# ScalarE's share of the tail: the last layer-norm normalisations split into blocks and interleaved with the graph-convolution turns

A Trainium2 kernel in raw Bass, reviewed for correctness before it was run.

## The reference

~~~python
import numpy as np
import jax
import jax.numpy as jnp
def _softmax(x, axis=-1):
    return jax.nn.softmax(x, axis=axis)
def _gelu(x):
    return jax.nn.gelu(x, approximate=True)
def _silu(x):
    return jax.nn.silu(x)
def _sigmoid(x):
    return jax.nn.sigmoid(x)
def _layernorm(x, axis=-1, eps=1e-05):
    m = jnp.mean(x, axis=axis, keepdims=True)
    v = jnp.var(x, axis=axis, keepdims=True)
    return (x - m) / jnp.sqrt(v + eps)
def _scatter_add(tgt, idx, src, axis=0):
    return tgt.at[idx].add(src)
def _segment_sum(src, seg, n):
    return jax.ops.segment_sum(src, seg, n)
kernel_name = 'mk_adj_resnorm_d2_adj_r2_f76ee5'
def setup_inputs(seed: int=0):
    np.random.seed(seed)
    _w = jnp.asarray
    def _rec_inputs():
        import jax
        import jax.numpy as jnp
        _gk = jax.random.key(seed)
        x = 7.22e-05 + 1 * jax.random.normal(jax.random.fold_in(_gk, 1), (16, 512, 128), jnp.float32)
        _w = (1.0 + jnp.arange(512, dtype=jnp.float32)) ** (-0.5)
        _w = _w / _w.mean()
        _pij = jnp.clip(0.015625 * _w[:, None] * _w[None, :], 0.0, 1.0)
        _a = jax.random.uniform(jax.random.fold_in(_gk, 2), (16, 512, 512)) < _pij
        _af = _a.astype(jnp.float32)
        adj = _af
        _nm = jnp.ones((16, 512), dtype=bool)
        nodemask = jnp.where(_nm, 1.0, 0.0).astype(jnp.float32)
        return (x, adj, nodemask)
    x, adj, nodemask = _rec_inputs()
    def _L0_gnn_setup():
        import jax, jax.numpy as jnp
        import numpy as np
        B, N, D, C, L = (64, 256, 128, 128, 5)
        EDGE_P = 0.02
        def _gru_cell(m, h, w_ih, w_hh, b_ih, b_hh):
            gi = m @ w_ih.T + b_ih
            gh = h @ w_hh.T + b_hh
            i_r, i_z, i_n = jnp.split(gi, 3, axis=-1)
            h_r, h_z, h_n = jnp.split(gh, 3, axis=-1)
            r = jax.nn.sigmoid(i_r + h_r)
            z = jax.nn.sigmoid(i_z + h_z)
            n = jnp.tanh(i_n + r * h_n)
            return (1.0 - z) * n + z * h
        key = jax.random.key(seed)
        ks = jax.random.split(key, 8)
        x = jax.random.normal(ks[0], (B, N, D), dtype=jnp.float32)
        adj = (jax.random.uniform(ks[1], (B, N, N)) < EDGE_P).astype(jnp.float32)
        mask = jnp.ones((B, N), dtype=jnp.float32)
        s = 1.0 / np.sqrt(C).astype(np.float32)
        weight = jax.random.uniform(ks[2], (L, C, C), minval=-s, maxval=s, dtype=jnp.float32)
        w_ih = jax.random.uniform(ks[3], (3 * C, C), minval=-s, maxval=s, dtype=jnp.float32)
        w_hh = jax.random.uniform(ks[4], (3 * C, C), minval=-s, maxval=s, dtype=jnp.float32)
        b_ih = jax.random.uniform(ks[5], (3 * C,), minval=-s, maxval=s, dtype=jnp.float32)
        b_hh = jax.random.uniform(ks[6], (3 * C,), minval=-s, maxval=s, dtype=jnp.float32)
        return dict(x=x, adj=adj, mask=mask, weight=weight, w_ih=w_ih, w_hh=w_hh, b_ih=b_ih, b_hh=b_hh)
    _L0_gnn_all = _L0_gnn_setup()
    _L0_gnn_in = {k: v for k, v in _L0_gnn_all.items() if k in ('weight', 'w_ih', 'w_hh', 'b_ih', 'b_hh')}
    del _L0_gnn_all
    def _L1_gnn_setup():
        import jax, jax.numpy as jnp
        import numpy as np
        GROUPS = [list(range(25)), [0, 1, 2, 3, 4, 5, 6, 7, 8], [0, 9, 10, 11, 12, 13, 14], [6, 7, 8, 12, 13, 14], [3, 4, 5, 9, 10, 11]]
        B, N, D_IN, D_HID = (4096, 25, 128, 256)
        def _graph_conv(x, adj, W, b):
            n = adj.shape[-1]
            A = adj + jnp.eye(n, dtype=adj.dtype)
            deg = jnp.sum(A, axis=-1)
            deg_safe = jnp.where(deg == 0, 1.0, deg)
            dinv = jnp.where(deg == 0, 0.0, deg_safe ** (-0.5))
            norm_adj = dinv[:, :, None] * A * dinv[:, None, :]
            support = jnp.einsum('bnd,de->bne', x, W)
            out = jnp.einsum('bnm,bme->bne', norm_adj, support) + b
            return jax.nn.relu(out)
        key = jax.random.key(seed)
        ks = jax.random.split(key, 7)
        s1 = float(np.sqrt(6.0 / (D_IN + D_HID)))
        s2 = float(np.sqrt(6.0 / (D_HID + D_IN)))
        return {'x': jax.random.normal(ks[0], (B, N, D_IN), dtype=jnp.float32), 'adj': jax.random.uniform(ks[1], (B, N, N), dtype=jnp.float32), 'W1': jax.random.uniform(ks[2], (5, D_IN, D_HID), jnp.float32, -s1, s1), 'b1': jnp.zeros((5, D_HID), dtype=jnp.float32), 'W2': jax.random.uniform(ks[3], (5, D_HID, D_IN), jnp.float32, -s2, s2), 'b2': jnp.zeros((5, D_IN), dtype=jnp.float32), 'fusion_w': jnp.ones((5,), dtype=jnp.float32)}
    _L1_gnn_all = _L1_gnn_setup()
    _L1_gnn_in = {k: v for k, v in _L1_gnn_all.items() if k in ('W1', 'b1', 'W2', 'b2', 'fusion_w')}
    del _L1_gnn_all
    return {'x': x, 'adj': adj, 'nodemask': nodemask, 'L0_gnn_weight': _L0_gnn_in['weight'], 'L0_gnn_w_ih': _L0_gnn_in['w_ih'], 'L0_gnn_w_hh': _L0_gnn_in['w_hh'], 'L0_gnn_b_ih': _L0_gnn_in['b_ih'], 'L0_gnn_b_hh': _L0_gnn_in['b_hh'], 'L1_gnn_W1': _L1_gnn_in['W1'], 'L1_gnn_b1': _L1_gnn_in['b1'], 'L1_gnn_W2': _L1_gnn_in['W2'], 'L1_gnn_b2': _L1_gnn_in['b2'], 'L1_gnn_fusion_w': _L1_gnn_in['fusion_w']}
def reference(x, adj, nodemask, L0_gnn_weight, L0_gnn_w_ih, L0_gnn_w_hh, L0_gnn_b_ih, L0_gnn_b_hh, L1_gnn_W1, L1_gnn_b1, L1_gnn_W2, L1_gnn_b2, L1_gnn_fusion_w):
    import jax
    import jax.numpy as jnp
    def _L0_gnn_ref(x, adj, mask, weight, w_ih, w_hh, b_ih, b_hh):
        import jax, jax.numpy as jnp
        import numpy as np
        B, N, D, C, L = (64, 256, 128, 128, 5)
        EDGE_P = 0.02
        def _gru_cell(m, h, w_ih, w_hh, b_ih, b_hh):
            gi = m @ w_ih.T + b_ih
            gh = h @ w_hh.T + b_hh
            i_r, i_z, i_n = jnp.split(gi, 3, axis=-1)
            h_r, h_z, h_n = jnp.split(gh, 3, axis=-1)
            r = jax.nn.sigmoid(i_r + h_r)
            z = jax.nn.sigmoid(i_z + h_z)
            n = jnp.tanh(i_n + r * h_n)
            return (1.0 - z) * n + z * h
        A = (adj != 0).astype(x.dtype)
        h = x
        for l in range(weight.shape[0]):
            m = jnp.einsum('bnd,de->bne', h, weight[l])
            agg = jnp.einsum('bij,bid->bjd', A, m)
            h = _gru_cell(agg, h, w_ih, w_hh, b_ih, b_hh)
        return h * mask[..., None]
    def _L1_gnn_ref(x, adj, W1, b1, W2, b2, fusion_w):
        import jax, jax.numpy as jnp
        import numpy as np
        GROUPS = [list(range(25)), [0, 1, 2, 3, 4, 5, 6, 7, 8], [0, 9, 10, 11, 12, 13, 14], [6, 7, 8, 12, 13, 14], [3, 4, 5, 9, 10, 11]]
        B, N, D_IN, D_HID = (4096, 25, 128, 256)
        def _graph_conv(x, adj, W, b):
            n = adj.shape[-1]
            A = adj + jnp.eye(n, dtype=adj.dtype)
            deg = jnp.sum(A, axis=-1)
            deg_safe = jnp.where(deg == 0, 1.0, deg)
            dinv = jnp.where(deg == 0, 0.0, deg_safe ** (-0.5))
            norm_adj = dinv[:, :, None] * A * dinv[:, None, :]
            support = jnp.einsum('bnd,de->bne', x, W)
            out = jnp.einsum('bnm,bme->bne', norm_adj, support) + b
            return jax.nn.relu(out)
        norm_w = jax.nn.softmax(fusion_w)
        fused = jnp.zeros_like(x)
        for g, idx_list in enumerate(GROUPS):
            idx = jnp.asarray(idx_list)
            x_g = x[:, idx, :]
            adj_g = adj[:, idx][:, :, idx]
            h = _graph_conv(x_g, adj_g, W1[g], b1[g])
            out_g = _graph_conv(h, adj_g, W2[g], b2[g])
            fused = fused.at[:, idx, :].add(norm_w[g] * out_g)
        return fused
    x = _layernorm(x + _L0_gnn_ref(x, adj, nodemask, L0_gnn_weight, L0_gnn_w_ih, L0_gnn_w_hh, L0_gnn_b_ih, L0_gnn_b_hh), axis=-1)
    x = _layernorm(x + _L1_gnn_ref(x, adj, L1_gnn_W1, L1_gnn_b1, L1_gnn_W2, L1_gnn_b2, L1_gnn_fusion_w), axis=-1)
    return x
_drawn_inputs = setup_inputs
def setup_inputs(seed=0):
    import zlib
    import numpy as np
    out = dict(_drawn_inputs(seed))
    spreads = {'L1_gnn_b1': (0.0, 0.8), 'L1_gnn_b2': (0.0, 2.0), 'L1_gnn_fusion_w': (1.0, 0.6)}
    factors = {'L1_gnn_W1': 3.957, 'L1_gnn_W2': 3.175}
    for name, (base, spread) in spreads.items():
        noise = np.random.default_rng([zlib.crc32(name.encode()), seed]).standard_normal(out[name].shape)
        drawn = base * np.exp(spread * noise) if base else spread * noise
        out[name] = jnp.asarray(drawn.astype(out[name].dtype))
    for name, factor in factors.items():
        out[name] = (out[name] * factor).astype(out[name].dtype)
    return out
~~~

## The kernel before

This version passed the check below.

Parts that the change does not touch are left out, as marked.

~~~python
from contextlib import ExitStack
import concourse.bass as bass
from concourse import mybir
ALU = mybir.AluOpType
ACT = mybir.ActivationFunctionType
AX_X = mybir.AxisListType.X
F32 = mybir.dt.float32
F16 = mybir.dt.float16
U32 = mybir.dt.uint32
P = 128
B, N, D = 16, 512, 128
L = 5
NI = N // P
K = B * L
LAST = K - B
GROUPS = [list(range(25)), [0, 1, 2, 3, 4, 5, 6, 7, 8], [0, 9, 10, 11, 12, 13, 14],
          [6, 7, 8, 12, 13, 14], [3, 4, 5, 9, 10, 11]]
G = len(GROUPS)
HID = 256
NH = HID // P
Q = 4
S = P // Q
NC = B // Q
EPS = 1e-5
WARM_UP = 7
WSCALE = 1024.0
UNSCALE = 1.0 / WSCALE
MIDDLE = (14, 62)
SEGMENTS = [0, (1, 13), 13, MIDDLE, 62, 63, 64, 65, 66, 67, 68, 69, 70, (71, 79), 79]
PARTS = [(0, 2), (2, 3), (3, 4)]
JOBS = G * len(PARTS)
PE_END = [("turn", 1), ("step", 80), ("turn", 2), ("step", 81)] + [("turn", t) for t in range(3, JOBS + 3)]
ACT_END = [("turn", 1), ("step", 80), ("turn", 2), ("turn", 3), ("turn", 4), ("turn", 5), ("step", 81), ("turn", 6),
           ("turn", 7), ("step", 82)] + [("turn", t) for t in range(8, JOBS + 2)]
DVE_END = [("step", 80), ("step", 81), ("turn", 3), ("step", 82), ("turn", 4), ("step", 83), ("turn", 5),
           ("turn", 6), ("turn", 7), ("normalise", 78), ("turn", 8), ("stats", 0), ("turn", 9), ("out", 0),
           ("turn", 10), ("normalise", 79)] + [("turn", t) for t in range(11, 14)] + [
    ("stats", 1), ("turn", 14), ("out", 1)] + [
    ("turn", t) for t in range(15, JOBS + 4)] + [("stats", 2), ("out", 2)]
def walk(eng, iteration, before=None):
    for seg in SEGMENTS:
        if isinstance(seg, int):
            if before and seg in before:
                before[seg]()
            iteration(seg, seg)
        else:
            with eng.Fori(seg[0], seg[1] - 3, 4) as k0:
                for j in range(4):
                    iteration(k0 + j, seg[0] + j)
def finish(order, iteration, **parts):
    for what, n in order:
        if what == "step":
            iteration(n, n)
        else:
            parts[what](n)
def job_of(j):
    return (j % G, *PARTS[j // G])
def members_of(g, flat):
    rows = S if max(GROUPS[g]) >= S // 2 else S // 2
    return flat.rearrange("p (x n) -> p x n", n=S)[:, :, 0:rows]
def graph_of(k):
    return k % B if isinstance(k, int) else (k & (B - 1))
def layer_of(k):
    return k // B if isinstance(k, int) else (k >> 4)
def half(k):
    return k // 2 if isinstance(k, int) else (k >> 1)
def quarter(k):
    return k // 4 if isinstance(k, int) else (k >> 2)
def runs_of(members):
    runs = []
    for m in members:
        if runs and runs[-1][-1] == m - 1:
            runs[-1].append(m)
        else:
            runs.append([m])
    return runs
def one(i):
    return slice(i, i + 1) if isinstance(i, int) else bass.ds(i, 1)
def graph_net_kernel(nc, x, adj, nodemask, weight, w_ih, w_hh, b_ih, b_hh, W1, b1, W2, b2, fusion_w, out):
    ctx = ExitStack()
    with ctx:
        def sb(name, shape, dt):
            return ctx.enter_context(nc.sbuf_tensor(name, shape, dt))
        def pb(name, shape):
            return ctx.enter_context(nc.psum_tensor(name, shape, F32))
        def sem(name):
            return ctx.enter_context(nc.semaphore(name))
        A16 = sb("A16", [P, B, NI, N], F16)
        HT = sb("HT", [P, B, 2, N], F16)
        H = sb("H", [P, B, N], F32)
        AS = sb("AS", [P, 2, NI, N], F32)
        XS = sb("XS", [P, 4, NI, D], F32)
        NAT = sb("NAT", [P, 2, 2, NI, D], F16)
        AG = sb("AG", [P, 2, 2, N], F16)
        HF = sb("HF", [P, 2, N], F32)
        Y = sb("Y", [P, 4, NI, D], F32)
        R = sb("R", [P, N], F32)
        Z = sb("Z", [P, N], F32)
        T = sb("T", [P, N], F32)
        NN = sb("NN", [P, N], F32)
        E = sb("E", [P, N], F32)
        WC = sb("WC", [P, L, 2, 3, D], F16)
        WH = sb("WH", [P, 2, 3, D], F16)
        BRZ = sb("BRZ", [P, 2], F32)
        BHN = sb("BHN", [P, 1], F32)
        IDF = sb("IDF", [P, P], F32)
        I32 = sb("I32", [P, S], F32)
        rows_m, rows_i, rows_h, rows_1 = 0, B * NI, B * NI + 3, B * NI + 6
        ROWS = sb("ROWS", [rows_1 + G * NH, P], F32)
        COLS = sb("COLS", [P, rows_1 + G * NH], F32)
        MASK = COLS[:, 0:rows_i].rearrange("p (b i) -> p b i", b=B)
        BI = COLS[:, rows_i:rows_h]
        BH = COLS[:, rows_h:rows_1]
        B1 = COLS[:, rows_1:].rearrange("p (g j) -> p g j", g=G)
        ST = sb("ST", [P, NI, 6], F32)
        MV = sb("MV", [P, 4 + len(PARTS), NI, 2], F32)
        VE = sb("VE", [P, 4 + len(PARTS), NI + 1], F32)
        RS = sb("RS", [P, 4 + len(PARTS), NI + 1], F32)
        NB = sb("NB", [P, 4, NI], F32)
        NHALF = sb("NHALF", [P, G * NC], F32)
        BD = sb("BD", [P, G, NC, Q, S], F32)
        X1 = sb("X1", [P, NC, D], F32)
        CM = sb("CM", [P, G, S], F32)
        CMT = sb("CMT", [P, G, S], F32)
        FW = sb("FW", [P, G], F32)
        FS = sb("FS", [P, 4], F32)
        MS = sb("MS", [P, G], F32)
        DEG = sb("DEG", [P, 3, G * NC], F32)
        DG = [DEG[:, i, :] for i in range(3)]
        scr = A16[:, B - 4:B, :, :].rearrange("p b i n -> p (b i n)").bitcast(F32)
        off = [0]
        def scratch(n):
            off[0] += n
            assert off[0] <= 4 * NI * N // 2
            return scr[:, off[0] - n:off[0]]
        WL = scratch(L * D).rearrange("p (l e) -> p l e", l=L)
        WLT = scratch(L * D).rearrange("p (l e) -> p l e", l=L)
        WI = scratch(3 * D).rearrange("p (g e) -> p g e", g=3)
        WHS = scratch(3 * D).rearrange("p (g e) -> p g e", g=3)
        WIT = scratch(3 * D)
        y_flat = Y[:, :, :, :].rearrange("p s i d -> p (s i d)")
        y_end = G * NC * S
        AM = y_flat[:, 0:y_end].rearrange("p (g c m) -> p g c m", g=G, c=NC)
        AT = y_flat[:, y_end:2 * y_end].rearrange("p (g c m) -> p g c m", g=G, c=NC)
        AB = y_flat[:, 2 * y_end:2 * y_end + NC * S].rearrange("p (c m) -> p c m", c=NC)
        AMF = y_flat[:, 0:y_end].rearrange("p (x m) -> p x m", m=S)
        as_flat = AS[:, :, :, :].rearrange("p s i n -> p (s i n)")
        W1S = as_flat[:, 0:G * HID].rearrange("p (g e) -> p g e", g=G)
        W2S = as_flat[:, G * HID:2 * G * HID].rearrange("p (g j e) -> p g j e", g=G, j=NH)
        B2S = as_flat[:, 2 * G * HID:2 * G * HID + G * D].rearrange("p (g e) -> p g e", g=G)
        w_end = 2 * G * HID + G * D
        YM = as_flat[:, w_end:w_end + NI * D].rearrange("p (i d) -> p i d", i=NI)
        lateA = A16[:, :, :, :].rearrange("p b i n -> p (b i n)").bitcast(F32)
        YT = lateA[:, 0:G * N].rearrange("p (g n) -> p g n", g=G)
        H1 = lateA[:, G * N:3 * G * N].rearrange("p (g j n) -> p g j n", g=G, j=NH)
        S2 = lateA[:, 3 * G * N:4 * G * N].rearrange("p (g c e) -> p g c e", g=G, c=NC)
        U = lateA[:, 4 * G * N:(4 * G + 2) * N].rearrange("p (s c e) -> p s c e", s=2, c=NC)
        FU = lateA[:, (4 * G + 2) * N:(4 * G + 3) * N].rearrange("p (c e) -> p c e", c=NC)
        ZO = lateA[:, (4 * G + 3) * N:(4 * G + 4) * N].rearrange("p (c e) -> p c e", c=NC)
# ... lines 160 to 166 left out
        MERGE = (pF, pAG, pR, pHN, pZ)
# ... lines 168 to 188 left out
        BD_STEPS = 4 + Q
# ... lines 190 to 193 left out
        a_cast = sem("a_cast")
        turn = [sem(f"turn{i}") for i in range(2)]
        hm = sem("hm")
        ag_mm = sem("ag_mm")
# ... lines 198 to 218 left out
        f_rs = sem("f_rs")
        f_nb = sem("f_nb")
        f_on = sem("f_on")
        c_a = sem("c_a")
        c_ae = sem("c_ae")
# ... lines 224 to 232 left out
        z_o = sem("z_o")
        block = ctx.enter_context(nc.Block())
        @block.sync
        def _(sp):
            def load_x(slot, b):
# ... lines 238 to 254 left out
            def transpose_x(b, s):
                sp.wait_ge(nat_lo, b + 1)
                sp.dma_start_transpose(HT[:, one(b), :, :].rearrange("p b h (i n) -> p (b h i) n", i=NI),
                                       NAT[:, s % 2, :, :, :].rearrange("p h i d -> p (h i d)"))\
                    .then_inc(turn[s % 2], 16)
            def transpose_h(k, s, b):
                sp.wait_ge(ag_mm, k - 1)
                sp.dma_start_transpose(NAT[:, s % 2, :, :, :].rearrange("p h i d -> p (h i) d"),
                                       HT[:, one(b), :, :].rearrange("p b h n -> p (b h n)"))\
                    .then_inc(turn[s % 2], 16)
            def next_a(k, s):
                sp.wait_ge(a_cast, k - 1)
# ... lines 267 to 281 left out
            def store_y(b, slot):
                sp.wait_ge(f_on, b + 1)
                sp.dma_start(out[one(b), S:P, :].rearrange("b p d -> p (b d)"),
                             Y[S:P, slot, 0, :]).then_inc(st_y[slot], 16)
                sp.dma_start(out[one(b), P:N, :].rearrange("b (i p) d -> p (b i) d", p=P),
                             Y[:, slot, 1:NI, :]).then_inc(st_y[slot], 16)
            def next_x_again(f, slot):
                sp.wait_ge(f_y, f + 1)
# ... lines 290 to 310 left out
            for i in range(2):
                sp.wait_ge(turn[i], 16 * (B // 2))
            with sp.Fori(1, L - 1) as l:
                with sp.Fori(0, B - 3, 4) as b0:
# ... lines 315 to 336 left out
            sp.wait_ge(st_z, 16 * NC)
        @block.gpsimd
        def _(pool):
            nc.gpsimd.memset(IDF[:, :], 0.0).then_inc(ident, 1)
# ... lines 341 to 350 left out
            def natural_lo(k, s):
                pool.wait_ge(nat_hi, k + 1)
                nc.gpsimd.tensor_tensor(NAT[:, s % 2, 1, :, :], XS[:, s % 4, :, :], NAT[:, s % 2, 0, :, :],
                                        ALU.subtract).then_inc(nat_lo, 1)
            def iteration(k, s):
                if LAST <= s - 1 < K - 1:
                    pool.wait_ge(n_a, k)
# ... lines 358 to 362 left out
                if s + 2 < B:
                    b = graph_of(k + 2)
                    pool.wait_ge(turn[s % 2], 16 * (half(k + 2) + 1))
                    nc.gpsimd.tensor_tensor(H[:, one(b), :], HT[:, one(b), 0, :], HT[:, one(b), 1, :],
                                            ALU.add).then_inc(hm, 1)
# ... lines 368 to 375 left out
                if LAST <= s - 4 < K:
                    f, w = k - 4 - LAST, (s - 4) % 4
                    pool.wait_ge(f_var, f + 1)
                    nc.gpsimd.tensor_tensor(RS[:, w, :], VE[:, w, :], NHALF[:, 0:NI + 1], ALU.pow).then_inc(f_rs, 1)
            natural_lo(0, 0)
            natural_lo(1, 1)
            natural_lo(2, 2)
            for b in range(2):
                pool.wait_ge(turn[b], 16)
                nc.gpsimd.tensor_tensor(H[:, b, :], HT[:, b, 0, :], HT[:, b, 1, :], ALU.add).then_inc(hm, 1)
            def prepare_adjacency():
# ... lines 387 to 410 left out
                assert n[0] == BD_STEPS
            walk(pool, iteration, {62: prepare_adjacency})
            for k in range(K, K + 4):
                iteration(k, k)
            for part, (c0, c1) in enumerate(PARTS):
                pool.wait_ge(z_v, 3 * part + 3)
                nc.gpsimd.tensor_tensor(RS[:, 4 + part, c0:c1], VE[:, 4 + part, c0:c1], NHALF[:, c0:c1],
                                        ALU.pow).then_inc(z_p, 1)
        @block.tensor
        def _(pe):
            mm = nc.tensor.matmul
# ... lines 422 to 435 left out
            def aggregate(k, s):
# ... lines 437 to 440 left out
                else:
                    if s == B - 1:
                        pe.wait_ge(nat_lo, B)
                        pe.wait_ge(a_cast, B)
                    pe.wait_ge(turn[s % 2], 16 * (half(k) + 1))
                if s > 1:
                    pe.wait_ge(ag_lo, k - 1)
                for h in range(2):
                    for i in range(NI):
                        last = mm(pA2[:, s % 2, :], NAT[:, s % 2, h, i, :], A16[:, one(b), i, :],
                                  start=(h == 0 and i == 0), stop=(h == 1 and i == NI - 1))
                last.then_inc(ag_mm, 1)
            def split_product(bank, w_hi, w_lo, v_hi, v_lo, start, stop):
# ... lines 454 to 456 left out
            def gates(k, s, between):
                b = graph_of(k)
                l = layer_of(k) if MIDDLE[0] <= s < MIDDLE[1] else s // B
                ht = [HT[:, one(b), h, :] for h in range(2)]
                pe.wait_ge(turn[s % 2], 16 * (half(k) + 1))
                if s == 0:
                    pe.wait_ge(cols_v, 1)
                if s > 0:
                    pe.wait_ge(t_v, k)
                split_product(pHN, WH[:, 0, 2, :], WH[:, 1, 2, :], ht[0], ht[1], True, True)
                if s > 0:
                    pe.wait_ge(sig_r, k)
                split_product(pR, WH[:, 0, 0, :], WH[:, 1, 0, :], ht[0], ht[1], True, False)
                if s > 0:
                    pe.wait_ge(sig_z, k)
                split_product(pZ, WH[:, 0, 1, :], WH[:, 1, 1, :], ht[0], ht[1], True, False)
                between()
                ag = [AG[:, s % 2, h, :] for h in range(2)]
                def wc(h, g):
                    if isinstance(l, int):
                        return WC[:, l, h, g, :]
                    return WC[:, one(l), h, g, :].rearrange("p l d -> p (l d)")
                pe.wait_ge(ag_lo, k + 1)
                split_product(pR, wc(0, 0), wc(1, 0), ag[0], ag[1], False, True).then_inc(r_mm, 1)
                if s > 0:
                    pe.wait_ge(u_v, k)
                split_product(pIN, wc(0, 2), wc(1, 2), ag[0], ag[1], True, True).then_inc(in_mm, 1)
                split_product(pZ, wc(0, 1), wc(1, 1), ag[0], ag[1], False, True).then_inc(z_mm, 1)
            def back(k, s):
                pe.wait_ge(h_v, k + 1)
                if s > LAST:
                    pe.wait_ge(f_ym, k - LAST)
                for i in range(NI):
                    last = nc.tensor.transpose(pF[:, i * P:(i + 1) * P], HF[:, s % 2, i * P:(i + 1) * P], IDF[:, :])
                last.then_inc(f_mm, 1)
            def iteration(k, s):
                if s + 1 < K:
                    aggregate(k + 1, s + 1)
                if s < K:
                    gates(k, s, lambda: back(k - 2, s - 2) if s - 2 >= LAST else None)
                elif s - 2 < K:
                    back(k - 2, s - 2)
            pe.wait_ge(prep_v, 1)
            for l in range(L):
                if l == 3:
                    pe.wait_ge(prep_v, 2)
                mm(MERGE[l][:, 0:3 * D], WLT[:, l, :], WIT, start=True, stop=True).then_inc(prep_t, 1)
            aggregate(0, 0)
            pe.wait_ge(ld_r, 16 * 4)
            rows = ROWS.shape[0]
            nc.tensor.transpose(pIN[:, 0:rows], ROWS[:, :], IDF[0:rows, 0:rows]).then_inc(prep_t, 1)
            banks_s, banks_d = (pHN, pIN), (pA2[:, 0, :], pA2[:, 1, :])
            def conv_a(j):
                g, c0, c1 = job_of(j)
                if j == 0:
                    pe.wait_ge(ld_g, 48)
                    pe.wait_ge(bd_p, BD_STEPS)
                if g == 0:
                    pe.wait_ge(f_nb, Q * c1)
                if j >= 1:
                    pe.wait_ge(c_ae, j)
                for c in range(c0, c1):
                    last = mm(members_of(g, pAG[:, c * P:(c + 1) * P]), X1[:, c, :],
                              members_of(g, BD[:, g, c, :, :].rearrange("p q n -> p (q n)")),
                              start=True, stop=True)
                last.then_inc(c_a, 1)
            def conv_b(j):
                g, c0, c1 = job_of(j)
                pe.wait_ge(c_ae, j + 1)
                for h, bank in enumerate((pR, pZ)):
                    if j == 0:
                        pe.wait_ge((sig_r, sig_z)[h], K)
                    if j >= 1:
                        pe.wait_ge(c_be, NH * (j - 1) + h + 1)
                    mm(members_of(g, bank[:, c0 * P:c1 * P]), W1S[:, g, h * P:(h + 1) * P],
                       members_of(g, YT[:, g, c0 * P:c1 * P]), start=True, stop=True).then_inc(c_b, 1)
            def conv_s(j):
                g, c0, c1 = job_of(j)
                pe.wait_ge(c_be, NH * (j + 1))
                if j == 0:
                    pe.wait_ge(u_v, K)
                if j >= 2:
                    pe.wait_ge(c_se, j - 1)
                bank = banks_s[j % 2]
                for c in range(c0, c1):
                    for h in range(NH):
                        last = mm(bank[:, c * P:(c + 1) * P], H1[:, g, h, c * P:(c + 1) * P], W2S[:, g, h, :],
                                  start=(h == 0), stop=(h == NH - 1))
                last.then_inc(c_s, 1)
            def conv_d(j):
                g, c0, c1 = job_of(j)
                pe.wait_ge(c_se, j + 1)
                if j >= 2:
                    pe.wait_ge(c_u, j - 1)
                bank = banks_d[j % 2]
                for c in range(c0, c1):
                    last = mm(bank[:, c * P:(c + 1) * P], BD[:, g, c, :, :].rearrange("p q n -> p (q n)"),
                              S2[:, g, c, :], start=True, stop=True)
                last.then_inc(c_d, 1)
            def turn_of(t):
                for fn, lag in ((conv_b, 1), (conv_a, 0), (conv_s, 2), (conv_d, 3)):
                    if 0 <= t - lag < JOBS:
                        fn(t - lag)
            walk(pe, iteration, {K - 1: lambda: turn_of(0)})
            finish(PE_END, iteration, turn=turn_of)
        @block.scalar
        def _(act):
            def natural_hi(k, s):
                act.wait_ge(ld_x[s % 4], 16 * (quarter(k) + 1))
                if s >= 2:
                    act.wait_ge(ag_mm, k - 1)
                    act.wait_ge(turn[s % 2], 16 * half(k))
                nc.scalar.activation(NAT[:, s % 2, 0, :, :], XS[:, s % 4, :, :], ACT.Copy).then_inc(nat_hi, 1)
            def aggregated_hi(k, s):
                act.wait_ge(ag_mm, k + 1)
                if s >= 2:
                    act.wait_ge(z_mm, k - 1)
                nc.scalar.activation(AG[:, s % 2, 0, :], pA2[:, s % 2, :], ACT.Copy).then_inc(ag_hi, 1)
            def state_hi(k, s):
                act.wait_ge(h_v, k + 1)
                b = graph_of(k)
                nc.scalar.activation(HT[:, one(b), 0, :], H[:, one(b), :], ACT.Copy).then_inc(h_hi, 1)
            def normalise(k, s):
                act.wait_ge(f_nb, k - LAST + 1)
                w = s % 4
                for i in range(NI):
                    last = nc.scalar.activation(Y[:, s % 4, i, :], Y[:, s % 4, i, :], ACT.Identity,
                                                bias=NB[:, w, i:i + 1], scale=RS[:, w, i:i + 1])
                last.then_inc(f_on, 1)
            def iteration(k, s):
                if s + 1 < K:
                    aggregated_hi(k + 1, s + 1)
                if s + 3 < B:
                    natural_hi(k + 3, s + 3)
                if LAST <= s - 5 < K:
                    normalise(k - 5, s - 5)
                if s < K:
                    act.wait_ge(r_mm, k + 1)
                    if s > 0:
                        act.wait_ge(t_v, k)
                    nc.scalar.activation(R[:, :], pR[:, :], ACT.Sigmoid, bias=BRZ[:, 0:1], scale=UNSCALE)\
                        .then_inc(sig_r, 1)
                if s < K:
                    if 0 <= s - 1 < LAST:
                        state_hi(k - 1, s - 1)
                    act.wait_ge(z_mm, k + 1)
                    if s > 0:
                        act.wait_ge(e_v, k)
                    nc.scalar.activation(Z[:, :], pZ[:, :], ACT.Sigmoid, bias=BRZ[:, 1:2], scale=UNSCALE)\
                        .then_inc(sig_z, 1)
                    act.wait_ge(u_v, k + 1)
                    if s > 0:
                        act.wait_ge(h_v, k)
                    nc.scalar.activation(NN[:, :], T[:, :], ACT.Tanh, bias=BI[:, 2:3], scale=UNSCALE)\
                        .then_inc(n_a, 1)
            act.dma_start(FW[:, :], fusion_w.partition_broadcast(P)).then_inc(ld_f, 16)
            for b in range(2):
                act.dma_start(XS[:, b, :, :], x[b, :, :].rearrange("(i p) d -> p i d", p=P)).then_inc(ld_x[b], 16)
            act.wait_ge(fw_max, 1)
            nc.scalar.activation(FW[:, :], FW[:, :], ACT.Exp, bias=FS[:, 0:1], scale=1.0).then_inc(prep_a, 1)
            natural_hi(0, 0)
            natural_hi(1, 1)
            act.wait_ge(prep_t, 1)
            nc.scalar.activation(WH[:, 0, :, :].rearrange("p g d -> p (g d)"), pZ[:, 0:3 * D], ACT.Copy,
                                 scale=WSCALE).then_inc(w_hi, 1)
            for l in range(L):
                act.wait_ge(prep_t, 3 + l)
                nc.scalar.activation(WC[:, l, 0, :, :].rearrange("p g d -> p (g d)"), MERGE[l][:, 0:3 * D],
                                     ACT.Copy, scale=WSCALE).then_inc(w_hi, 1)
            aggregated_hi(0, 0)
            natural_hi(2, 2)
            act.wait_ge(cols_v, 1)
            def turn_of(t):
                if 0 <= t - 1 < JOBS:
                    j = t - 1
                    g, c0, c1 = job_of(j)
                    for h, bank in enumerate((pR, pZ)):
                        act.wait_ge(c_b, NH * j + h + 1)
                        nc.scalar.activation(members_of(g, H1[:, g, h, c0 * P:c1 * P]),
                                             members_of(g, bank[:, c0 * P:c1 * P]), ACT.Relu,
                                             bias=B1[:, g, h:h + 1]).then_inc(c_be, 1)
                if 0 <= t < JOBS:
                    g, c0, c1 = job_of(t)
                    act.wait_ge(c_a, t + 1)
                    nc.scalar.activation(members_of(g, YT[:, g, c0 * P:c1 * P]),
                                         members_of(g, pAG[:, c0 * P:c1 * P]), ACT.Copy).then_inc(c_ae, 1)
                if 0 <= t - 2 < JOBS:
                    j = t - 2
                    g, c0, c1 = job_of(j)
                    act.wait_ge(c_s, j + 1)
                    nc.scalar.activation(S2[:, g, c0:c1, :].rearrange("p c e -> p (c e)"),
                                         (pHN, pIN)[j % 2][:, c0 * P:c1 * P], ACT.Copy).then_inc(c_se, 1)
            walk(act, iteration, {K - 1: lambda: turn_of(0)})
            finish(ACT_END, iteration, turn=turn_of)
        @block.vector
        def _(dve):
            v = nc.vector
            links = [0]
            def link(ins):
                links[0] += 1
                ins.then_inc(chain, 1)
                dve.wait_ge(chain, links[0])
            def cast_adjacency(k, s):
                dve.wait_ge(ld_a[s % 2], 16 * (half(k) + 1))
                v.tensor_scalar(A16[:, one(graph_of(k)), :, :].rearrange("p b i n -> p (b i n)"),
                                AS[:, s % 2, :, :].rearrange("p i n -> p (i n)"), 0.0, None,
                                ALU.not_equal).then_inc(a_cast, 1)
            def aggregated_lo(k, s):
                dve.wait_ge(ag_hi, k + 1)
                v.tensor_tensor(AG[:, s % 2, 1, :], pA2[:, s % 2, :], AG[:, s % 2, 0, :], ALU.subtract).then_inc(ag_lo, 1)
            dve.wait_ge(ld_f, 16)
            link(v.tensor_reduce(FS[:, 1:2], FW[:, :], AX_X, ALU.max))
            v.tensor_scalar(FS[:, 0:1], FS[:, 1:2], -1.0, None, ALU.mult).then_inc(fw_max, 1)
            dve.wait_ge(prep_a, 1)
            link(v.tensor_reduce(FS[:, 2:3], FW[:, :], AX_X, ALU.add))
            link(v.reciprocal(FS[:, 3:4], FS[:, 2:3]))
            link(v.tensor_scalar(FW[:, :], FW[:, :], FS[:, 3:4], None, ALU.mult))
            dve.wait_ge(prep_t, 1)
            v.tensor_copy(WIT, pR[:, 0:3 * D])
            dve.wait_ge(prep_t, 2)
            v.tensor_copy(WLT[:, 0:4, :].rearrange("p l d -> p (l d)"), pIN[:, :]).then_inc(prep_v, 1)
            v.tensor_copy(WLT[:, 4, :], pHN[:, 0:D])
            def split_lo(dst_hi, dst_lo, bank):
                src = bank[:, 0:3 * D].rearrange("p (g d) -> p g d", g=3)
                return v.scalar_tensor_tensor(out=dst_lo, in0=src, scalar=WSCALE, in1=dst_hi,
                                              op0=ALU.mult, op1=ALU.subtract)
            dve.wait_ge(w_hi, 1)
            split_lo(WH[:, 0, :, :], WH[:, 1, :, :], pZ).then_inc(prep_v, 1)
            for l in range(L):
                dve.wait_ge(w_hi, 2 + l)
                split_lo(WC[:, l, 0, :, :], WC[:, l, 1, :, :], MERGE[l]).then_inc(wsplit_l, 1)
                if l == 0:
                    cast_adjacency(0, 0)
                if l == 2:
                    cast_adjacency(1, 1)
            dve.wait_ge(prep_t, 3 + L)
            link(v.tensor_copy(COLS[:, :], pIN[:, 0:COLS.shape[1]]))
            v.tensor_tensor(BRZ[:, :], BI[:, 0:2], BH[:, 0:2], ALU.add)
            v.tensor_scalar(BHN[:, :], BH[:, 2:3], WSCALE, None, ALU.mult).then_inc(cols_v, 1)
            aggregated_lo(0, 0)
            cast_adjacency(2, 2)
            for q in range(Q):
                v.tensor_copy(I32[S * q:S * q + S, :], IDF[S * q:S * q + S, S * q:S * q + S])
            def residual_stats(k, s):
                if LAST <= s - 3 < K:
                    f = k - 3 - LAST
                    dve.wait_ge(f_y, f + 1)
                    for i in range(NI):
                        last = v.bn_stats(ST[:, i, :], Y[:, (s - 3) % 4, i, :])
                    last.then_inc(f_st, 1)
            def layer_norm_scale(k, s):
                if LAST <= s - 4 < K:
                    f, w, n = k - 4 - LAST, (s - 4) % 4, (s - 4) % 4
                    dve.wait_ge(f_rs, f + 1)
                    v.scalar_tensor_tensor(out=NB[:, w, :], in0=MV[:, w, :, 0], scalar=-1.0, in1=RS[:, w, 0:NI],
                                           op0=ALU.mult, op1=ALU.mult)
                    v.tensor_scalar(X1[S * n:S * n + S, one(quarter(f)), :], Y[0:S, n, 0:1, :],
                                    MV[0:S, w, 0, 0:1], RS[0:S, w, NI:NI + 1],
                                    ALU.subtract, ALU.mult).then_inc(f_nb, 1)
            def iteration(k, s):
                if 0 <= s - 1 < K:
                    j, b = k - 1, graph_of(k - 1)
                    h_in = H[:, one(b), :]
                    h_out = H[:, one(b), :] if s - 1 < LAST else HF[:, (s - 1) % 2, :]
                    if s - 1 < LAST or s - 1 == K - 1:
                        dve.wait_ge(n_a, j + 1)
                    if s < B - 1:
                        dve.wait_ge(hm, B if s == B - 2 else j + 1)
                    if s - 1 < LAST or s - 1 == K - 1:
                        v.tensor_tensor(E[:, :], h_in, NN[:, :], ALU.subtract).then_inc(d_v, 1)
                if s + 1 < K:
                    aggregated_lo(k + 1, s + 1)
                if 0 <= s - 1 < K:
                    dve.wait_ge(d_v, j + 1)
                    dve.wait_ge(sig_z, j + 1)
                    v.tensor_tensor(E[:, :], E[:, :], Z[:, :], ALU.mult).then_inc(e_v, 1)
                if 0 <= s - 1 < K:
                    dve.wait_ge(e_v, j + 1)
                    if s - 1 >= LAST + 2:
                        dve.wait_ge(f_mm, j - LAST - 1)
                    v.tensor_tensor(h_out, E[:, :], NN[:, :], ALU.add).then_inc(h_v, 1)
                if s < K:
                    residual_stats(k, s)
                if s < K:
                    dve.wait_ge(sig_r, k + 1)
                    if s > 0:
                        dve.wait_ge(n_a, k)
                    v.scalar_tensor_tensor(out=T[:, :], in0=pHN[:, :], scalar=BHN[:, 0:1], in1=R[:, :],
                                           op0=ALU.add, op1=ALU.mult).then_inc(t_v, 1)
                if s < K:
                    dve.wait_ge(t_v, k + 1)
                    dve.wait_ge(in_mm, k + 1)
                    v.tensor_tensor(T[:, :], pIN[:, :], T[:, :], ALU.add).then_inc(u_v, 1)
                if 0 <= s - 1 < LAST:
                    b = graph_of(k - 1)
                    dve.wait_ge(h_hi, k)
                    v.tensor_tensor(HT[:, one(b), 1, :], H[:, one(b), :], HT[:, one(b), 0, :],
                                    ALU.subtract).then_inc(h_lo, 1)
                if LAST <= s - 2 < K:
                    f = k - 2 - LAST
                    dve.wait_ge(f_mm, f + 1)
                    if s - 2 > LAST:
                        dve.wait_ge(f_y, f)
                    v.tensor_tensor(YM[:, :, :], pF[:, :].rearrange("p (i d) -> p i d", i=NI),
                                    MASK[:, one(f), :].rearrange("p b i -> p i b").to_broadcast([P, NI, D]), ALU.mult).then_inc(f_ym, 1)
                if s - 2 == K - 1:
                    slot = (s - 2) % 4
                    dve.wait_ge(f_ym, B)
                    dve.wait_ge(f_y, B - 1)
# ... lines 766 to 776 left out
                if LAST <= s - 3 < K:
                    f, w = k - 3 - LAST, (s - 3) % 4
                    for i in range(NI):
                        last = v.bn_aggr(MV[:, w, i, :], ST[:, i, :])
                    last.then_inc(f_mv, 1)
                    dve.wait_ge(f_mv, f + 1)
                    v.tensor_scalar(VE[:, w, 0:NI], MV[:, w, :, 1], 1.0 + EPS, EPS * EPS, ALU.mult, ALU.add)
                    v.tensor_scalar(VE[:, w, NI:NI + 1], MV[:, w, 0:1, 1], EPS, None, ALU.add).then_inc(f_var, 1)
                if s >= K:
                    layer_norm_scale(k, s)
# ... lines 787 to 800 left out
            def scale_biases():
# ... lines 802 to 804 left out
                link(last)
            def turn_of(t):
                if 0 <= t - 3 < JOBS:
                    j = t - 3
                    g, c0, c1 = job_of(j)
# ... lines 810 to 812 left out
                    v.scalar_tensor_tensor(out=U[:, j % 2, c0:c1, :],
# ... lines 814 to 816 left out
                                           op0=ALU.mult, op1=ALU.add).then_inc(c_u, 1)
                if 0 <= t - 4 < JOBS:
                    j = t - 4
                    g, c0, c1 = job_of(j)
# ... lines 821 to 824 left out
                    v.scalar_tensor_tensor(out=fused, in0=U[:, j % 2, c0:c1, :], scalar=0.0,
                                           in1=X1[:, c0:c1, :] if g == 0 else fused,
                                           op0=ALU.max, op1=ALU.add).then_inc(c_f, 1)
            def normalise(k):
                f, w = k - LAST, k % 4
                dve.wait_ge(f_on, f)
                for i in range(NI):
                    last = v.tensor_scalar(Y[:, w, i, :], Y[:, w, i, :], MV[:, w, i, 0:1], RS[:, w, i:i + 1],
                                           ALU.subtract, ALU.mult)
                last.then_inc(f_on, 1)
            def stats_of(part):
                c0, c1 = PARTS[part]
# ... lines 837 to 846 left out
            def out_of(part):
# ... lines 848 to 852 left out
                last.then_inc(z_o, 1)
            walk(dve, iteration, {63: sum_degrees, 64: transpose_adjacency, 65: scale_biases})
            finish(DVE_END, iteration, turn=turn_of, normalise=normalise, stats=stats_of,
                   out=out_of)
_INS = ['x', 'adj', 'nodemask', 'L0_gnn_weight', 'L0_gnn_w_ih', 'L0_gnn_w_hh', 'L0_gnn_b_ih', 'L0_gnn_b_hh',
        'L1_gnn_W1', 'L1_gnn_b1', 'L1_gnn_W2', 'L1_gnn_b2', 'L1_gnn_fusion_w']
def kernel(**inputs):
# ... lines 860 to 864 left out
    for name in _INS:
        a = _np.ascontiguousarray(inputs[name])
        arrays[f"in_{name}_dram"] = a
        args.append(nc.dram_tensor(f"in_{name}_dram", a.shape, mybir.dt.from_np(a.dtype), kind="ExternalInput").ap())
    args.append(nc.dram_tensor("out_dram", (B, N, D), F32, kind="ExternalOutput").ap())
# ... lines 870 to 873 left out
~~~

## The change

In the tail, ScalarE both normalises the last graphs of the first layer norm and evacuates PSUM for the graph-convolution jobs. The change splits the normalisations of steps 76 and 77 into four one-block activations each and places one block between consecutive turns. A turn's evacuation then waits behind one short activation instead of four. The `f_nb` wait stays on a graph's first block and the `f_on` increment on its last.

~~~diff
--- before.py
+++ after.py
@@ -29,10 +29,12 @@
 SEGMENTS = [0, (1, 13), 13, MIDDLE, 62, 63, 64, 65, 66, 67, 68, 69, 70, (71, 79), 79]
 PARTS = [(0, 2), (2, 3), (3, 4)]
 JOBS = G * len(PARTS)
 PE_END = [("turn", 1), ("step", 80), ("turn", 2), ("step", 81)] + [("turn", t) for t in range(3, JOBS + 3)]
-ACT_END = [("turn", 1), ("step", 80), ("turn", 2), ("turn", 3), ("turn", 4), ("turn", 5), ("step", 81), ("turn", 6),
-           ("turn", 7), ("step", 82)] + [("turn", t) for t in range(8, JOBS + 2)]
+ACT_END = [("turn", 1), ("step", 80), ("turn", 2), ("turn", 3), ("turn", 4), ("turn", 5), ("block", 0), ("turn", 6),
+           ("block", 1), ("turn", 7), ("block", 2), ("turn", 8), ("block", 3), ("turn", 9), ("block", 4),
+           ("turn", 10), ("block", 5), ("turn", 11), ("block", 6), ("turn", 12), ("block", 7)] + [
+    ("turn", t) for t in range(13, JOBS + 2)]
 DVE_END = [("step", 80), ("step", 81), ("turn", 3), ("step", 82), ("turn", 4), ("step", 83), ("turn", 5),
            ("turn", 6), ("turn", 7), ("normalise", 78), ("turn", 8), ("stats", 0), ("turn", 9), ("out", 0),
            ("turn", 10), ("normalise", 79)] + [("turn", t) for t in range(11, 14)] + [
     ("stats", 1), ("turn", 14), ("out", 1)] + [
@@ -575,15 +577,17 @@
             def state_hi(k, s):
                 act.wait_ge(h_v, k + 1)
                 b = graph_of(k)
                 nc.scalar.activation(HT[:, one(b), 0, :], H[:, one(b), :], ACT.Copy).then_inc(h_hi, 1)
-            def normalise(k, s):
-                act.wait_ge(f_nb, k - LAST + 1)
+            def normalise(k, s, blocks=range(NI)):
+                if 0 in blocks:
+                    act.wait_ge(f_nb, k - LAST + 1)
                 w = s % 4
-                for i in range(NI):
-                    last = nc.scalar.activation(Y[:, s % 4, i, :], Y[:, s % 4, i, :], ACT.Identity,
+                for i in blocks:
+                    last = nc.scalar.activation(Y[:, w, i, :], Y[:, w, i, :], ACT.Identity,
                                                 bias=NB[:, w, i:i + 1], scale=RS[:, w, i:i + 1])
-                last.then_inc(f_on, 1)
+                if NI - 1 in blocks:
+                    last.then_inc(f_on, 1)
             def iteration(k, s):
                 if s + 1 < K:
                     aggregated_hi(k + 1, s + 1)
                 if s + 3 < B:
@@ -646,9 +650,12 @@
                     act.wait_ge(c_s, j + 1)
                     nc.scalar.activation(S2[:, g, c0:c1, :].rearrange("p c e -> p (c e)"),
                                          (pHN, pIN)[j % 2][:, c0 * P:c1 * P], ACT.Copy).then_inc(c_se, 1)
             walk(act, iteration, {K - 1: lambda: turn_of(0)})
-            finish(ACT_END, iteration, turn=turn_of)
+            def block_of(n):
+                k = 76 + n // NI
+                normalise(k, k, [n % NI])
+            finish(ACT_END, iteration, turn=turn_of, block=block_of)
         @block.vector
         def _(dve):
             v = nc.vector
             links = [0]
~~~

## The check

The check is the build for the chip, then a run in the instruction-level simulator with its race detector on. The run must end, and the outputs must be finite and agree with the reference within bounds. The ways it can end:

A. it passes
B. a data race: two accesses to the same memory (SBUF, PSUM or DRAM) that nothing orders, a PSUM bank conflict among them
C. a semaphore race: a wait that different increments can meet, or an increment or clear that is not ordered with a wait and can change what the wait sees
D. deadlock or hang: instructions wait on each other for ever, whether the build finds the cycle, the simulator stops, or the run times out
E. NaN or inf turns up in an output or on the way
F. wrong values: finite, but they differ from the reference by more than the check allows
G. a read of memory that was never written or still holds another tile's data, or an access out of bounds
H. the build refuses the kernel: no space, an operand or instruction that the hardware rules do not allow, or a check of the builder such as low-precision accumulation
I. the chip stops the program with an error

## The review, before the run

The order of instructions on ScalarE changes; no arithmetic does. The main risk is a cross-engine wait that the old order satisfied, so semaphore progress comes first.

**Which normalisations move.** `LAST` is 64. Old ACT steps 80, 81 and 82 ran `normalise` for 75, 76 and 77. Step 80 stays. Blocks 0–3 cover k = 76 and blocks 4–7 cover k = 77, by `k = 76 + n // NI`. No block is lost or repeated.

**`f_on` counts.** Graph 75 brings `f_on` to 12, block 3 to 13 and block 7 to 14. VectorE then handles 78 and 79, each with `dve.wait_ge(f_on, f)`. For 78, f = 14, so VectorE waits for block 7. The total remains 16, but the moment at which 14 arrives has moved.

**Where 14 is needed.** `DVE_END` is unchanged: `("turn", 7), ("normalise", 78), ("turn", 8)`. VectorE's turn t issues job t−3 and increments `c_u` once. When VectorE reaches `normalise(78)` it has done jobs 0–4, so `c_u` = 5.

**Where 14 is produced.** Previously step 82 followed ACT turn 7. Now block 7 follows ACT turn 12. ACT must therefore finish turns 8–12 while VectorE stands before its turn 8.

**PE under that condition.** PE turn t runs `conv_b(t-1)`, `conv_a(t)`, `conv_s(t-2)`, `conv_d(t-3)`.
- `conv_d(j)` has `pe.wait_ge(c_u, j - 1)`.
- PE turn 9 runs `conv_d(6)`, which needs `c_u` ≥ 5. That is met.
- In PE turn 10, `conv_b(9)` needs `c_ae` ≥ 10 and `c_be` ≥ 17 and 18, all from ACT turns up to 9. That is met.
- `conv_a(10)` is a g = 0 job and needs `f_nb` ≥ 16, which VectorE step 83 gave before turn 5. That is met.
- `conv_s(8)` needs `c_be` ≥ 18 and `c_se` ≥ 7. That is met.
- `conv_d(7)` needs `c_se` ≥ 8, which is met, and `c_u` ≥ 6. The sixth `c_u` comes from VectorE turn 8, which is behind `normalise(78)`. PE stops here.

**ACT under that condition.** ACT completes turn 10, whose inputs `conv_b(9)`, `conv_a(10)` and `conv_s(8)` precede `conv_d(7)` on PE. It then runs block 5 and enters turn 11. That turn begins with `act.wait_ge(c_b, NH * j + h + 1)` for j = 10, so `c_b` ≥ 21. Only `conv_b(10)` in PE turn 11 supplies it; `c_b` stands at 20. ACT stops with blocks 6 and 7 unissued and `f_on` at 13.

**The cycle.** VectorE waits for `f_on` 14 from ACT. ACT waits for `c_b` 21 from PE. PE waits for `c_u` 6 from VectorE. The waits stand in each engine's own program order, so a later instruction cannot overtake them. The Trainium skill's "Debugging Trainium Hangs" page lists an unsatisfiable set of semaphore waits among the causes of a kernel-level hang. No timing avoids this one: the two U slots let PE run only about two jobs ahead of VectorE, while the new order needs five ACT turns beyond VectorE's position.

**Checked and found safe.**
- `f_nb`: block 0 needs 13 (VectorE step 80) and block 4 needs 14 (step 81). Neither depends on later ACT work. Blocks 1–3 and 5–7 follow those waits on the same engine.
- `Y`, `NB`, `RS`: steps 76 and 77 use slots 0 and 1. The next norm to use them would be k = 80 and 81, which do not exist.
- `store_y` waits `f_on` ≥ b + 1, and the increment sits on the last block, as before.
- Numerics: each block keeps its `bias` and `scale` column, and `w` equals the old `s % 4`.
- Closures: `blocks=range(NI)` keeps the old behaviour for other calls, and `last` is defined whenever the increment is reached.
- PSUM: blocks touch only SBUF, and the bank handshakes are unchanged.

The place deserving least trust is `("turn", 12), ("block", 7)` in `ACT_END` against `("normalise", 78)` before `("turn", 8)` in `DVE_END`.

Chances: A 2%, B 1%, C 1%, D 95%, E 0%, F 0%, G 0%, H 1%, I 0%.

Forecast: D.

## The result

The version deadlocked.

~~~text
DeadlockException: Deadlock detected!
simulate(): machine quiescent with 28 timeline(s) still parked — deadlock:
  core 0 I-2719: parked on DeviceAcquire { device: Engine { engine: PE, component: WAIT_STAGE }, role: OTHER, parts: DeviceParts { mask: 65535, mode: 0 } }
  core 0 I-2719: parked on SemWait { wait: SyncWait { sync_type: semaphore, id: 168, ant_name: Some("c_u"), wait_mode: sem_ge_imm, wait_value: Some(6), wait_reg: None }, receive_overhead_ns: 29 }
  core 0 I-2721: parked on DeviceAcquire { device: Engine { engine: PE, component: WAIT_STAGE }, role: OTHER, parts: DeviceParts { mask: 65535, mode: 0 } }
  core 0 I-3499: parked on SemWait { wait: SyncWait { sync_type: semaphore, id: 163, ant_name: Some("c_b"), wait_mode: sem_ge_imm, wait_value: Some(21), wait_reg: None }, receive_overhead_ns: 8 }
  core 0 I-3501: parked on DeviceAcquire { device: Engine { engine: Activation, component: WAIT_STAGE }, role: OTHER, parts: DeviceParts { mask: 65535, mode: 0 } }
  core 0 I-3503: parked on DeviceAcquire { device: Engine { engine: Activation, component: WAIT_STAGE }, role: OTHER, parts: DeviceParts { mask: 65535, mode: 0 } }
  core 0 I-3505: parked on DeviceAcquire { device: Engine { engine: Activation, component: WAIT_STAGE }, role: OTHER, parts: DeviceParts { mask: 65535, mode: 0 } }
  core 0 I-3506: parked on DeviceAcquire { device: Engine { engine: Activation, component: WAIT_STAGE }, role: OTHER, parts: DeviceParts { mask: 65535, mode: 0 } }
  core 0 I-3508: parked on DeviceAcquire { device: Engine { engine: Activation, component: WAIT_STAGE }, role: OTHER, parts: DeviceParts { mask: 65535, mode: 0 } }
  core 0 I-3510: parked on DeviceAcquire { device: Engine { engine: Activation, component: WAIT_STAGE }, role: OTHER, parts: DeviceParts { mask: 65535, mode: 0 } }
  core 0 I-3512: parked on DeviceAcquire { device: Engine { engine: Activation, component: WAIT_STAGE }, role: OTHER, parts: DeviceParts { mask: 65535, mode: 0 } }
  core 0 I-3514: parked on DeviceAcquire { device: Engine { engine: Activation, component: WAIT_STAGE }, role: OTHER, parts: DeviceParts { mask: 65535, mode: 0 } }
  core 0 I-3521: parked on DeviceAcquire { device: Engine { engine: Activation, component: ISSUE_QUEUE }, role: OTHER, parts: DeviceParts { mask: 65535, mode: 0 } }
  core 0 I-4600: parked on SemWait { wait: SyncWait { sync_type: semaphore, id: 160, ant_name: Some("f_on"), wait_mode: sem_ge_imm, wait_value: Some(14), wait_reg: None }, receive_overhead_ns: 7 }
  core 0 I-4601: 
~~~

## The repair

A later version passed the same check. Against the failing version:

~~~diff
--- before.py
+++ after.py
@@ -28,23 +28,23 @@
 MIDDLE = (14, 62)
 SEGMENTS = [0, (1, 13), 13, MIDDLE, 62, 63, 64, 65, 66, 67, 68, 69, 70, (71, 79), 79]
 PARTS = [(0, 2), (2, 3), (3, 4)]
 JOBS = G * len(PARTS)
 PE_END = [("turn", 1), ("step", 80), ("turn", 2), ("step", 81)] + [("turn", t) for t in range(3, JOBS + 3)]
 ACT_END = [("turn", 1), ("step", 80), ("turn", 2), ("turn", 3), ("turn", 4), ("turn", 5), ("block", 0), ("turn", 6),
            ("block", 1), ("turn", 7), ("block", 2), ("turn", 8), ("block", 3), ("turn", 9), ("block", 4),
            ("turn", 10), ("block", 5), ("turn", 11), ("block", 6), ("turn", 12), ("block", 7)] + [
     ("turn", t) for t in range(13, JOBS + 2)]
-DVE_END = [("step", 80), ("step", 81), ("turn", 3), ("step", 82), ("turn", 4), ("step", 83), ("turn", 5),
-           ("turn", 6), ("turn", 7), ("normalise", 78), ("turn", 8), ("stats", 0), ("turn", 9), ("out", 0),
-           ("turn", 10), ("normalise", 79)] + [("turn", t) for t in range(11, 14)] + [
-    ("stats", 1), ("turn", 14), ("out", 1)] + [
-    ("turn", t) for t in range(15, JOBS + 4)] + [("stats", 2), ("out", 2)]
+DVE_END = [("step", 80), ("step", 81), ("turn", 3), ("step", 82), ("turn", 4), ("step", 83)] + [
+    ("turn", t) for t in range(5, 9)] + [("stats", 0), ("turn", 9), ("out", 0)] + [
+    ("turn", t) for t in range(10, 14)] + [("normalise", 78), ("stats", 1), ("turn", 14), ("out", 1),
+    ("turn", 15), ("normalise", 79)] + [
+    ("turn", t) for t in range(16, JOBS + 4)] + [("stats", 2), ("out", 2)]
 def walk(eng, iteration, before=None):
     for seg in SEGMENTS:
         if isinstance(seg, int):
             if before and seg in before:
                 before[seg]()
             iteration(seg, seg)
         else:
             with eng.Fori(seg[0], seg[1] - 3, 4) as k0:
                 for j in range(4):
~~~

## Why

`ACT_END` now produces something late, and `DVE_END` still needs it early. `DVE_END` places `("normalise", 78)` between `("turn", 7)` and `("turn", 8)`. That call begins with `dve.wait_ge(f_on, f)`, where f = 78 − 64 = 14. In the version before, ScalarE made `f_on` 14 in `("step", 82)`, straight after its turn 7. In the new order the fourteenth increment belongs to `("block", 7)`, which stands behind `("turn", 12)`.

The three waits in the report, each placed in its engine's order:

- **VectorE.** A turn t handles job t − 3 and ends the U instruction with `.then_inc(c_u, 1)`. After turn 7 it has done jobs 0 to 4, so `c_u` is 5. Next stands `normalise(78)`, and only then turn 8, which would raise `c_u` to 6. It parks at I-4600 on `f_on` ≥ 14.
- **PE.** A turn runs `conv_b(t-1)`, `conv_a(t)`, `conv_s(t-2)`, `conv_d(t-3)` in that order. In turn 9, `conv_d(6)` needs `c_u` ≥ 5 and passes. In turn 10, `conv_b(9)` brings `c_b` to 20, and `conv_a(10)` and `conv_s(8)` follow. Then `conv_d(7)` meets `pe.wait_ge(c_u, j - 1)`, which is 6. It parks at I-2719. `conv_b(10)`, the source of the 21st `c_b`, is in turn 11 behind this wait.
- **ScalarE.** It finishes turn 10 and block 5, then enters turn 11 with j = 10. `act.wait_ge(c_b, NH * j + h + 1)` asks for 2·10 + 0 + 1 = 21. It parks at I-3499. Block 6, turn 12 and block 7 stand behind it, and `f_on` is 13.

So VectorE waits for ScalarE, ScalarE for PE, and PE for VectorE. The printed values 14, 21 and 6 match this count exactly.

The repair leaves `ACT_END` alone and rewrites `DVE_END`. The line that breaks the cycle moves `("normalise", 78)` behind turn 13. VectorE's turn 8 now gives `c_u` 6 without waiting on `f_on`. That frees `conv_d(7)`, then `conv_b(10)`, then ScalarE's turn 11. Turn 9 gives `c_u` 7 and frees `conv_d(8)`, after which PE's turn 12 supplies ScalarE's turn 12 and block 7 can run. This is a cure: the wait stays, and its producer can now always be reached.

Moving `("normalise", 79)` is also needed, though only relative to 78. It waits for `f_on` 15, which `normalise(78)` itself increments, so left after turn 10 it would wait on a later instruction of its own engine. Its exact place after turn 15 does not bear on the cycle. The `stats` and `out` entries keep their places among the turns and play no part.

By the printed waits, `normalise(78)` could stand as early as just after turn 9, with 79 behind it (not run). The report is cut off after I-4601, so the remaining parked timelines are not identified. VectorE's wait lines inside `turn_of` are left out, but the three printed semaphore waits already close the cycle.

## On a chip

The chip would hang too: the cycle comes from the order and wait values in the code, which no timing changes, and the Trainium skill's "TensorE: Matmul & The Clock Gate" page lets PE pull only LDWEIGHTS ahead while ScalarE and VectorE are strict FIFO. Its "Debugging Trainium Hangs" page lists unsatisfiable semaphore waits as a cause of kernel hangs; no chip run is shown.

## The review in hindsight

The review was right, and it predicted all three parked waits with their values. The deciding step was to set `("turn", 12), ("block", 7)` against `("normalise", 78)` before `("turn", 8)`, and then count how far PE could go with `c_u` held at 5.

One explanation is loose. It says "the two U slots let PE run only about two jobs ahead of VectorE". PE does not touch U in the printed code. What `pe.wait_ge(c_u, j - 1)` guards is `conv_d`'s own output, `bank = banks_d[j % 2]`, the two halves of `pA2`. The limit of two jobs is the same, so the forecast is unaffected.

## What to carry to other kernels

When work is moved later in one engine's order, list every semaphore it increments and find each waiter in the other engines' orders, including lists that the change does not edit. Then hold that waiter in place and count how far the remaining engines can run; a double-buffered bank lets its producer go only two jobs past a stopped consumer. If the moved increment lies beyond that reach, the increment can come back within it or the waiter can move as well; if the waiter moves, check the place of anything that depends on the waiter's own increments.
